# A change to a kernel

A Trainium2 kernel in Tile for eight cores. Each change is traced through the code before it is run; then its result is given, and at the end why.

## The inputs

From the reference program:

~~~python
kernel_name = 'mk_adaln_d1_jaxref_r8_02c83b'
~~~

The reference program's inputs, by name, type and shape, before any split over the cores:

~~~text
L0_attn_x: bfloat16 [2, 512, 512]
L0_attn_wq: bfloat16 [512, 4096]
L0_attn_wk: bfloat16 [512, 1024]
L0_attn_wv: bfloat16 [512, 1024]
L0_attn_wo: bfloat16 [4096, 512]
L0_ffn_w12: bfloat16 [1024, 512]
L0_ffn_b12: bfloat16 [1024]
L0_ffn_w3: bfloat16 [512, 512]
L0_ffn_b3: bfloat16 [512]
L0_c: bfloat16 [2, 512]
L0_wmod: bfloat16 [512, 3072]
~~~

## The kernel

This version passes the check below.

~~~python
from contextlib import ExitStack
import numpy as np
import ml_dtypes
import concourse.bass as bass
import concourse.tile as tile
from concourse import mybir
from concourse.libnrt import (
    CoreAddress,
    get_dma_mask_from_physical,
    logical_to_physical_core_id,
)
BF = mybir.dt.bfloat16
F32 = mybir.dt.float32
ACT = mybir.ActivationFunctionType
OP = mybir.AluOpType
AX = mybir.AxisListType
ENG = mybir.EngineType
GROUP = ("core_b", "hbm")
ORDER = """
K1@0 K0@1 rawK1 m1K1 Q2@2 m2K1 rawK0 daK1 m2K0 Q1@0 dbK1 m1K0 rawQ2 daK0 m1Q2 Q0@1 dbK0 m2Q2 rawQ1 daQ2 m1Q1 Q5@2 dbQ2
m2Q1 rawQ0 daQ1 m2Q0 Q3@0 dbQ1 m1Q0 rawQ5 daQ0 m1Q5 Q6@1 m2Q5 dbQ0 rawQ3 daQ5 m1Q3 S022@0 m2Q3 dbQ5 Q4@2 rawQ6 tt022
daQ3 m1Q6 ex022 dbQ3 S012@1 m2Q6 S032@2 tt012 rawQ4 S011@0 gb daQ6 Q7@0 tt032 ex012 dbQ6 rc022 m2Q4 ex032 S031@1 pn022
rc012 m1Q4 S030@2 V3@1 tt011 rawQ7 pn012 rc032 tt030 daQ4 ex011 V1@2 ve3 pn032 m1Q7 S020@0 S033@2 ve1 rc011 tt031 V2@0
ex030 dbQ4 m2Q7 pn011 S131@1 ex031 rc030 tt033 daQ7 ve2 rc031 tt020 dbQ7 ex033 S112@2 tt131 pn031 S132@0 ex020 V0@1
rc033 tt132 pn030 ex131 S130@1 rc020 tt112 pn033 ex132 tt130 S133@0 S013@2 pn020 T031@0 ve0 rc131 tt133 ex130 Xtr
S023@1 go pn131 rc132 tt023 S010@0 ex133 M@2 pn132 rc130 tt013 ex023 te031 pn130 S111@1 T030@1 ex013 rc133 tt010 pn133
tt111 S021@2 Mag S120@0 te030 ex010 S110@1 T131@0 ex112 rc013 rc023 rc010 T130@1 tt021 pn013 ex111 pn023 tt110 W03@0
ex021 rc112 rc111 te131 pn010 ta130 pn112 S113@2 rc021 Msg T010@0 pn111 tt113 oe03 S101@1 Mm W13@1 pn021 tt101 ex113
Mb tt120 ex110 S123@2 rc113 S121@1 te010 oe13 pn113 S102@0 T020@1 ex120 rc110 tt102 W01@0 pn110 tt123 Ma S122@0 ex101
rc120 tt121 Mtr T110@0 pn120 ex123 rc101 tt122 S001@2 S100@1 O3@1 pn101 ex121 rc123 te110 pn123 ex122 rc121 tt001
pn121 te020 ex102 ex001 rc122 rc102 tt100 S002@0 pn122 oe01 S103@2 T021@0 rc001 tt002 S000@1 W11@2 tt103 ex100 pn001
te021 pn102 ex002 T121@1 tt000 rc100 S003@0 ex103 T120@0 rc002 pn100 te121 ex000 pn002 W02@0 rc103 tt003 oe11 te120
pn103 ex003 T100@1 rc000 W12@2 oe02 pn000 rc003 te100 pn003 W10@0 oe12 T000@0 O1@2 oe10 te000 pm3 G1 snd3 G2 G3 W00@2
G4 O2@0 G0 oe00 pm1 snd1 O0a@1 pm2 snd2 O0b@0 pm0 snd0 pm0b snd0b
"""
SWAP_BY_DMA = ('K0', 'K1', 'Q0', 'Q1', 'Q2', 'Q3', 'Q4', 'Q5', 'Q6', 'Q7')
NT = 512
HD = 128
def input_shard_spec():
    return {
        "L0_attn_x": ("core_a", None, None),
        "L0_attn_wq": (None, GROUP),
        "L0_attn_wk": (None, GROUP),
        "L0_attn_wv": (None, GROUP),
        "L0_attn_wo": (GROUP, None),
        "L0_c": ("core_a", None),
        "L0_ffn_w12": (("core_a", "core_b", "hbm"), None),
        "L0_ffn_w3": (("core_a", "core_b", "hbm"), None),
    }
def _rope_tables():
    theta, factor, hi_ff, lo_ff, orig = 500000.0, 8.0, 4.0, 1.0, 1024
    inv = 1.0 / theta ** (np.arange(0, HD, 2, dtype=np.float64) / HD)
    wavelen = 2.0 * np.pi / inv
    low_wl, high_wl = orig / lo_ff, orig / hi_ff
    smooth = (orig / wavelen - lo_ff) / (hi_ff - lo_ff)
    scaled = np.where(wavelen > low_wl, inv / factor, inv)
    mid = (wavelen <= low_wl) & (wavelen >= high_wl)
    scaled = np.where(mid, (1 - smooth) * inv / factor + smooth * inv, scaled).astype(np.float32)
    freqs = np.arange(NT, dtype=np.float32)[:, None] * scaled[None, :]
    cos, sin = np.cos(freqs).T, np.sin(freqs).T
    cos_t = np.concatenate([cos, cos], axis=0)
    sin_t = np.concatenate([sin, -sin], axis=0)
    return cos_t.astype(ml_dtypes.bfloat16), sin_t.astype(ml_dtypes.bfloat16)
def kernel(tc, ins, outs):
    nc = tc.nc
    x_d = ins["L0_attn_x"]
    wq_d, wk_d, wv_d, wo_d = (ins["L0_attn_w" + n] for n in "qkvo")
    w12_d, b12_d, w3_d, b3_d = (ins["L0_ffn_" + n] for n in ("w12", "b12", "w3", "b3"))
    c_d, wmod_d = ins["L0_c"], ins["L0_wmod"]
    out_d = outs[0]
    pid = nc.sync.partition_id()
    cos_np, sin_np = _rope_tables()
    eye = np.eye(128, dtype=ml_dtypes.bfloat16)
    tri = np.where(np.tril(np.ones((128, 128), dtype=bool)), 0.0, -1e30).astype(ml_dtypes.bfloat16)
    ca_np = np.concatenate([eye, np.roll(eye, 64, axis=1)], axis=1)
    cb_np = np.concatenate([cos_np, sin_np, tri], axis=1)
    ca_d = nc.inline_tensor(ca_np, name="consts_a")
    cb_d = nc.inline_tensor(cb_np, name="consts_b")
    with ExitStack() as st:
        cp = st.enter_context(tc.sbuf_pool(name="const", bufs=1))
        wp = st.enter_context(tc.sbuf_pool(name="work", bufs=3))
        psum = st.enter_context(tc.psum_pool(name="psum", bufs=1))
        early = ExitStack()
        ep = early.enter_context(tc.sbuf_pool(name="prologue", bufs=1))
        early.enter_context(tc.manual_schedule(engines={ENG.PE, ENG.SP, ENG.DVE, ENG.Activation, ENG.Pool}))
        def bank(kind, slot, name):
            if kind == "t":
                return psum.tile([128, 1024], BF, name=name, tag=f"t{slot}")
            return psum.tile([128, 512], F32, name=name, tag=f"{kind}{slot}")
        wz = cp.tile([128, 512], BF, name="wz")
        nc.vector.memset(wz[:], 0.0)
        def warm(n, slot):
            t = bank("s", slot, "warm")
            for _ in range(n):
                nc.tensor.matmul(t[:], lhsT=wz[:, 0:128], rhs=wz[:], start=True, stop=True)
        c_sb = cp.tile([128, 4], BF, name="c_sb")
        nc.gpsimd.dma_start(out=c_sb[:], in_=c_d[0].rearrange("(p k) -> p k", k=4))
        x_sb = ep.tile([128, 4, 512], BF, name="x_sb")
        for t, q in ((0, nc.sync), (1, nc.scalar), (2, nc.sync), (3, nc.sync)):
            q.dma_start(out=x_sb[:, t, :], in_=x_d[0][t * 128 : (t + 1) * 128, :])
        consts_a = cp.tile([128, 256], BF, name="consts_a")
        nc.scalar.dma_start(out=consts_a[:], in_=ca_d[:, :])
        ident, perm = consts_a[:, 0:128], consts_a[:, 128:256]
        wmod = ep.tile([128, 4, 1024], BF, name="wmod")
        wmod_v = wmod_d.rearrange("(p k) n -> p k n", k=4)
        for j, q in ((0, nc.sync), (1, nc.scalar)):
            q.dma_start(out=wmod[:, :, j * 512 : (j + 1) * 512], in_=wmod_v[:, :, j * 512 : (j + 1) * 512])
        w12_sb = ep.tile([128, 512], BF, name="w12_sb")
        nc.sync.dma_start(out=w12_sb[:], in_=w12_d[:, :])
        w3_sb = ep.tile([64, 512], BF, name="w3_sb")
        nc.sync.dma_start(out=w3_sb[:], in_=w3_d[:, :])
        wk = cp.tile([128, 4, 256], BF, name="wk")
        nc.sync.dma_start(out=wk[:], in_=wk_d.rearrange("(k p) n -> p k n", p=128))
        cs = cp.tile([128, 1024], BF, name="cs")
        nc.sync.dma_start(out=cs[:], in_=cb_d[:, 0:1024])
        cos_t, sin_t = cs[:, 0:512], cs[:, 512:1024]
        wq = [cp.tile([128, 4, 512], BF, name=f"wq{j}") for j in range(2)]
        wq_v = wq_d.rearrange("(k p) n -> p k n", p=128)
        nc.sync.dma_start(out=wq[0][:], in_=wq_v[:, :, 0:512])
        mask = cp.tile([128, 512], BF, name="mask")
        nc.gpsimd.memset(mask[:, 0:384], 0.0)
        nc.sync.dma_start(out=mask[:, 384:512], in_=cb_d[:, 1024:1152])
        wv = cp.tile([128, 4, 256], BF, name="wv")
        nc.sync.dma_start(out=wv[:], in_=wv_d.rearrange("(k p) n -> p k n", p=128))
        nc.sync.dma_start(out=wq[1][:], in_=wq_v[:, :, 512:1024])
        blk = pid % 4
        wmb = cp.tile([128, 4, 4, 128], BF, name="wmb")
        wo = cp.tile([128, 8, 512], BF, name="wo")
        b12 = cp.tile([128, 1024], BF, name="b12")
        nc.gpsimd.memset(b12[:], 0.0)
        b3 = cp.tile([128, 512], BF, name="b3")
        xm = cp.tile([128, 512], BF, name="xm")
        def load_gate_weights():
            nc.gpsimd.memset(wmb[0:1, 0, 0, 0:1], 0.0)
            for j, sec in enumerate((2, 5, 3, 4)):
                nc.sync.dma_start(out=wmb[:, :, j, :], in_=wmod_v[:, :, bass.ds(blk * 128 + sec * 512, 128)])
        def load_output_weights():
            nc.gpsimd.memset(wo[0:1, 0, 0:1], 0.0)
            nc.sync.dma_start(out=wo[:], in_=wo_d.rearrange("(h p) n -> p h n", p=128))
            nc.sync.dma_start(out=b12[0:1, :], in_=b12_d[:].unsqueeze(0))
            nc.sync.dma_start(out=b3[:], in_=b3_d[:].unsqueeze(0).broadcast_to([128, 512]))
            nc.sync.dma_start(out=xm[:], in_=x_d[0][bass.ds(blk * 128, 128), :])
        halves = cp.tile([128, 4], F32, name="halves")
        nc.gpsimd.memset(halves[:], -0.5)
        ones = cp.tile([128, 128], BF, name="ones")
        nc.gpsimd.memset(ones[:], 1.0)
        mean = cp.tile([128, 128], BF, name="mean")
        nc.gpsimd.memset(mean[:], 1.0 / 128)
        gath = [cp.tile([128, 2, 3, 256], BF, name=f"gath{p}") for p in range(2)]
        gath4 = cp.tile([128, 512], BF, name="gath4")
        stats = cp.tile([128, 4, 6], F32, name="stats")
        mv = cp.tile([128, 4, 2], F32, name="mv")
        rstd = cp.tile([128, 4], F32, name="rstd")
        xh = ep.tile([128, 4, 512], BF, name="xh")
        th = cp.tile([128, 4], F32, name="th")
        ch = cp.tile([128, 4], F32, name="ch")
        sc = cp.tile([128, 4], BF, name="sc")
        scb = cp.tile([128, 4, 128], BF, name="scb")
        mod1 = cp.tile([128, 8], F32, name="mod1")
        def rstd_pair(t0, between):
            for t in (t0, t0 + 1):
                nc.vector.bn_aggr(mv[:, t, :], stats[:, t, :])
            between()
            nc.vector.tensor_scalar(rstd[:, t0 : t0 + 2], mv[:, t0 : t0 + 2, 1], 1e-5, None, OP.add)
            nc.gpsimd.tensor_tensor(rstd[:, t0 : t0 + 2], rstd[:, t0 : t0 + 2], halves[:, 0:2], OP.pow)
        def normalize(t):
            nc.vector.tensor_scalar(xh[:, t, :], x_sb[:, t, :], mv[:, t, 0:1], rstd[:, t : t + 1], OP.subtract, OP.mult)
        mod_ps = {}
        def mod_cols(slot, base):
            t = mod_ps[slot] = bank("mm", slot // 4, "mod_ps")
            for j in range(4):
                for k in range(4):
                    nc.tensor.matmul(
                        t[:, j : j + 1],
                        lhsT=wmod[:, k, base + j * 128 : base + (j + 1) * 128],
                        rhs=sc[:, k : k + 1],
                        start=(k == 0),
                        stop=(k == 3),
                    )
        pts = [bank("t", j, "hT_ps") for j in range(2)]
        def transpose_x(t):
            for k in range(4):
                nc.tensor.transpose(
                    pts[k // 2][:, (k % 2) * 512 + t * 128 : (k % 2) * 512 + (t + 1) * 128], xh[:, t, k * 128 : (k + 1) * 128], ident
                )
        warm(14, 0)
        nc.vector.bn_stats(stats[:, 0, :], x_sb[:, 0, :])
        nc.vector.bn_stats(stats[:, 1, :], x_sb[:, 1, :])
        nc.vector.bn_stats(stats[:, 2, :], x_sb[:, 2, :])
        nc.scalar.activation(out=th[:], in_=c_sb[:], func=ACT.Tanh, scale=0.5)
        rstd_pair(0, lambda: nc.vector.tensor_scalar(ch[:], c_sb[:], 0.5, None, OP.mult))
        nc.vector.bn_stats(stats[:, 3, :], x_sb[:, 3, :])
        rstd_pair(2, lambda: nc.vector.scalar_tensor_tensor(sc[:], th[:], 1.0, ch[:], OP.add, OP.mult))
        nc.scalar.activation(out=scb[:], in_=sc[:].unsqueeze(2).broadcast_to([128, 4, 128]), func=ACT.Copy)
        for t in range(4):
            normalize(t)
        transpose_x(0)
        mod_cols(4, 512)
        for t in (1, 2, 3):
            transpose_x(t)
        mod_cols(0, 0)
        nc.vector.tensor_scalar(mod1[:, 4:8], mod_ps[4][:, 0:4], 1.0, None, OP.add)
        nc.vector.tensor_copy(out=mod1[:, 0:4], in_=mod_ps[0][:, 0:4])
        hT = [cp.tile([128, 512], BF, name=f"hT{k}") for k in range(4)]
        for k in range(4):
            src = pts[k // 2][:, (k % 2) * 512 : (k % 2 + 1) * 512]
            if k < 2:
                nc.vector.tensor_scalar(hT[k][:], src, mod1[:, 4 + k : 5 + k], mod1[:, k : k + 1], OP.mult, OP.add)
            else:
                nc.scalar.activation(out=hT[k][:], in_=src, func=ACT.Identity, scale=mod1[:, 4 + k : 5 + k], bias=mod1[:, k : k + 1])
        mine_w = cp.tile([128, 768], BF, name="mine_w")
        wt_bank = bank("mm", 2, "wT_ps")[:].bitcast(BF)
        wt_ps = [wt_bank[:, 0:512], wt_bank[:, 512:1024]]
        for k in range(4):
            nc.tensor.transpose(wt_ps[0][:, k * 128 : (k + 1) * 128], w12_sb[:, k * 128 : (k + 1) * 128], ident)
        for k in range(4):
            nc.tensor.transpose(wt_ps[1][:, k * 64 : (k + 1) * 64], w3_sb[:, k * 128 : (k + 1) * 128], ident[0:64, 0:64])
        nc.vector.tensor_copy(out=mine_w[:, 0:512], in_=wt_ps[0])
        nc.vector.tensor_scalar(mine_w[:, 512:768], wt_ps[1][:, 0:256], 0.5, None, OP.mult)
        early.close()
        lp = st.enter_context(tc.sbuf_pool(name="late", bufs=1))
        st.enter_context(tc.manual_schedule(engines={ENG.PE, ENG.SP, ENG.DVE, ENG.Activation, ENG.Pool}))
        qT = [cp.tile([128, 512], BF, name=f"qT{h}") for h in range(8)]
        kT = [cp.tile([128, 512], BF, name=f"kT{h}") for h in range(2)]
        v_sb = [cp.tile([128, 256], BF, name=f"v{t}") for t in range(4)]
        op = {}
        live = {}
        def define(name):
            def wrap(fn):
                op[name] = fn
                return fn
            return wrap
        def head(h, dst, w, col, scale):
            @define(h)
            def _(slot):
                acc = live["acc" + h] = bank("mm", slot, "qk_ps")
                for k in (0, 2, 1, 3):
                    nc.tensor.matmul(acc[:], lhsT=w[:, k, col : col + 128], rhs=hT[k][:], start=(k == 0), stop=(k == 3))
            @define("raw" + h)
            def _():
                raw = live["raw" + h] = wp.tile([128, 512], BF, name="raw", tag="raw", bufs=4)
                nc.scalar.activation(out=raw[:], in_=live["acc" + h][:], func=ACT.Copy, scale=scale)
            def times_cos(eng):
                m1 = dst
                if h not in SWAP_BY_DMA:
                    m1 = live["m1" + h] = wp.tile([128, 512], BF, name="m1", tag="m1", bufs=4)
                eng.tensor_tensor(m1[:], live["raw" + h][:], cos_t, OP.mult)
            op["m1" + h] = lambda: times_cos(nc.vector)
            op["g1" + h] = lambda: times_cos(nc.gpsimd)
            @define("m2" + h)
            def _():
                m2 = live["m2" + h] = wp.tile([128, 512], BF, name="m2", tag="m2", bufs=5)
                nc.vector.tensor_mul(m2[:], live["raw" + h][:], sin_t)
            def swap_add(a, b):
                nc.gpsimd.dma_start(out=dst[a : a + 64, :], in_=live["m2" + h][b : b + 64, :], accum_op=OP.add)
            op["da" + h] = lambda: swap_add(0, 64)
            op["db" + h] = lambda: swap_add(64, 0)
            @define("F" + h)
            def _(slot):
                r = live["r" + h] = bank("mm", slot, "rope_ps")
                nc.tensor.matmul(r[:], lhsT=ident, rhs=live["m1" + h][:], start=True, stop=False)
                nc.tensor.matmul(r[:], lhsT=perm, rhs=live["m2" + h][:], start=False, stop=True)
            @define("re" + h)
            def _():
                nc.scalar.activation(out=dst[:], in_=live["r" + h][:], func=ACT.Copy)
        for kv in range(2):
            head(f"K{kv}", kT[kv], wk, kv * 128, HD ** -0.5)
        for h in range(8):
            head(f"Q{h}", qT[h], wq[h // 4], (h % 4) * 128, 1.0)
        def v_block(t):
            @define(f"V{t}")
            def _(slot):
                acc = live[f"V{t}"] = bank("mm", slot, "v_ps")
                for k in range(4):
                    nc.tensor.matmul(
                        acc[:, 0:256], lhsT=hT[k][:, t * 128 : (t + 1) * 128], rhs=wv[:, k, :], start=(k == 0), stop=(k == 3)
                    )
            @define(f"ve{t}")
            def _():
                nc.scalar.activation(out=v_sb[t][:], in_=live[f"V{t}"][:, 0:256], func=ACT.Copy)
        for t in range(4):
            v_block(t)
        oT = {}
        def scores(kv, i, hh):
            n = (i + 1) * 128
            key = f"{kv}{i}{hh}"
            @define("S" + key)
            def _(slot):
                s = live["s" + key] = bank("s", slot, "s_ps")
                nc.tensor.matmul(s[:, 0:n], lhsT=qT[kv * 4 + hh][:, i * 128 : n], rhs=kT[kv][:, 0:n], start=True, stop=True)
            @define("tt" + key)
            def _():
                sm = live["sm" + key] = wp.tile([128, n], F32, name="sm", tag=f"sm{i}", bufs=(8, 6, 4, 3)[i])
                nm = live["nm" + key] = wp.tile([128, 1], F32, name="nm", tag="nm", bufs=32)
                nc.vector.tensor_tensor_reduce(
                    out=sm[:],
                    in0=live["s" + key][:, 0:n],
                    in1=mask[:, 512 - n : 512],
                    scale=-1.0,
                    scalar=3e38,
                    op0=OP.add,
                    op1=OP.min,
                    accum_out=nm[:],
                )
            @define("ex" + key)
            def _():
                p = live["p" + key] = wp.tile([128, n], BF, name="p", tag=f"p{i}", bufs=(8, 5, 4, 4)[i])
                ssum = live["ssum" + key] = wp.tile([128, 1], F32, name="ssum", tag="ssum", bufs=32)
                nc.scalar.activation(
                    out=p[:], in_=live["sm" + key][:], func=ACT.Exp, bias=live["nm" + key][:], scale=-1.0, accum_out=ssum[:]
                )
            @define("rc" + key)
            def _():
                rs = live["rs" + key] = wp.tile([128, 1], F32, name="rs", tag="rs", bufs=32)
                nc.vector.reciprocal(rs[:], live["ssum" + key][:])
            @define("pn" + key)
            def _():
                q = live["pn" + key] = wp.tile([128, n], BF, name="pn", tag=f"pn{i}", bufs=8)
                nc.gpsimd.tensor_scalar(q[:], live["p" + key][:], live["rs" + key][:], 1.0, OP.mult, OP.mult)
        def turn(kv, i, g):
            key = f"{kv}{i}{g}"
            m = min(2, i + 1 - 2 * g)
            @define("T" + key)
            def _(slot):
                pt = live["pt" + key] = bank("t", slot, "pT_ps")
                for j in range(m):
                    c0 = (2 * g + j) * 128
                    for hh in range(4):
                        nc.tensor.transpose(
                            pt[:, j * 512 + hh * 128 : j * 512 + (hh + 1) * 128], live[f"pn{kv}{i}{hh}"][:, c0 : c0 + 128], ident
                        )
            def evacuate(on_act):
                pT = live["pT" + key] = wp.tile([128, m * 512], BF, name="pT", tag=f"pT{m}", bufs=4)
                if on_act:
                    nc.scalar.activation(out=pT[:], in_=live["pt" + key][:, 0 : m * 512], func=ACT.Copy)
                else:
                    nc.vector.tensor_copy(out=pT[:], in_=live["pt" + key][:, 0 : m * 512])
            op["te" + key] = lambda: evacuate(False)
            op["ta" + key] = lambda: evacuate(True)
        def weigh(kv, i):
            @define(f"W{kv}{i}")
            def _(slot):
                acc = live[f"o{kv}{i}"] = bank("mm", slot, "o_ps")
                for j in range(i + 1):
                    pT = live[f"pT{kv}{i}{j // 2}"]
                    off = (j % 2) * 512
                    nc.tensor.matmul(
                        acc[:], lhsT=v_sb[j][:, kv * 128 : (kv + 1) * 128], rhs=pT[:, off : off + 512], start=(j == 0), stop=(j == i)
                    )
            @define(f"oe{kv}{i}")
            def _():
                o = oT[kv, i] = wq[kv][:, i, :]
                nc.scalar.activation(out=o, in_=live[f"o{kv}{i}"][:], func=ACT.Copy)
        for kv in range(2):
            for i in range(4):
                for hh in range(4):
                    scores(kv, i, hh)
                for g in range((i + 2) // 2):
                    turn(kv, i, g)
                weigh(kv, i)
        recv = [cp.tile([128, 4, 256], BF, name=f"recv{h}") for h in range(2)]
        wT = cp.tile([128, 8, 768], BF, name="wT")
        gall = cp.tile([128, 8, 512], BF, name="gall")
        cc = st.enter_context(
            tc.collective(replica_groups=[list(range(8))], shared_outs=[recv[0][:], recv[1][:], *(g[:] for g in gath), gath4[:], wT[:], gall[:]], sems=9)
        )
        sem_w, sem_m, sem_r0, sem_r1, *sems_y = cc.sems
        @define("Xtr")
        def _():
            cc.remote_dma_broadcast_einops(wT[:], mine_w[:], remote_sem=sem_w, repeat="R p f -> S p R f")
            cc.wait_inc(sem_w, 16, acquire=[wT[:]])
        gm = lp.tile([128, 4, 512], BF, name="gm")
        mine_g = cp.tile([128, 512], BF, name="mine_g")
        sgn = cp.tile([128, 256], F32, name="sgn")
        mag = cp.tile([128, 256], F32, name="mag")
        @define("M")
        def _(slot):
            g_ps = live["M"] = bank("mm", slot, "g_ps")
            for k in range(4):
                nc.tensor.matmul(g_ps[:], lhsT=scb[:, k, :], rhs=wmb[:, k, :, :], start=(k == 0), stop=(k == 3))
        op["gb"] = load_gate_weights
        op["go"] = load_output_weights
        op["Msg"] = lambda: nc.vector.tensor_scalar(sgn[:], live["M"][:, 0:256], 0.0, 0.5, OP.is_ge, OP.subtract)
        op["Ma"] = lambda: nc.scalar.activation(out=mine_g[:, 256:384], in_=live["M"][:, 256:384], func=ACT.Copy)
        op["Mb"] = lambda: nc.vector.tensor_scalar(mine_g[:, 384:512], live["M"][:, 384:512], 1.0, None, OP.add)
        op["Mag"] = lambda: nc.scalar.activation(out=mag[:], in_=live["M"][:, 0:256], func=ACT.Abs, scale=2.0)
        op["Mm"] = lambda: nc.vector.scalar_tensor_tensor(mine_g[:, 0:256], mag[:], 0.5, sgn[:], OP.max, OP.mult)
        @define("Mtr")
        def _():
            cc.remote_dma_broadcast_einops(gall[:], mine_g[:], remote_sem=sem_m, repeat="R p f -> S p R f")
            cc.wait_inc(sem_m, 16, acquire=[gall[:]])
            nc.sync.dma_start(out=gm[:], in_=gall[:].rearrange("p (b r) n -> p b r n", b=2)[:, bass.ds(pid // 4, 1), :, :])
        def send(arm, to, out_ap, in_ap, sem):
            me = arm.logical % 8
            phys = logical_to_physical_core_id(arm.logical - me + to, arm.node_id_4)
            dst = CoreAddress.from_physical(phys)
            cc.remote_dma(
                out_ap,
                in_ap,
                remote_sem=sem,
                pid=dst.pnc,
                routing_id=dst.rid,
                dma_engine_mask=get_dma_mask_from_physical(arm.pa.phys, phys),
            )
        def project_out(i, name, c0, w, kind):
            part = live[f"part{i}"]
            @define("O" + name)
            def _(slot):
                acc = live["O" + name] = bank(kind, slot, "pj_ps")
                for kv in range(2):
                    for h in range(4):
                        nc.tensor.matmul(
                            acc[:, 0:w],
                            lhsT=oT[kv, i][:, h * 128 : (h + 1) * 128],
                            rhs=wo[:, kv * 4 + h, c0 : c0 + w],
                            start=(kv == 0 and h == 0),
                            stop=(kv == 1 and h == 3),
                        )
        def gate_and_send(i, name, src, c0, w):
            part = live[f"part{i}"]
            @define("pm" + name)
            def _():
                nc.vector.tensor_mul(
                    part[:, c0 : c0 + w].rearrange("p (s n) -> p s n", n=128),
                    live["O" + src][:, 0:w].rearrange("p (s n) -> p s n", n=128),
                    gm[:, c0 // 128 : (c0 + w) // 128, 0:128],
                )
            @define("snd" + name)
            def _():
                for arm in tc.SwitchCoreId([ENG.Pool], n=128):
                    me = arm.logical % 8
                    for p in range(c0 // 256, (c0 + w) // 256):
                        send(arm, (me & 4) | i, recv[p][:, me % 4, :], part[:, p * 256 : (p + 1) * 256], (sem_r0, sem_r1)[p])
        for i in range(4):
            live[f"part{i}"] = lp.tile([128, 512], BF, name=f"part{i}")
        for i in range(1, 4):
            project_out(i, str(i), 0, 512, "mm" if i > 1 else "s")
            gate_and_send(i, str(i), str(i), 0, 512)
        project_out(0, "0a", 0, 256, "s")
        project_out(0, "0b", 256, 256, "s")
        gate_and_send(0, "0", "0a", 0, 256)
        gate_and_send(0, "0b", "0b", 256, 256)
        V = nc.vector
        gb3 = lp.tile([128, 512], F32, name="gb3")
        w3g = lp.tile([128, 4, 8, 64], BF, name="w3g")
        gb = gm[:, :, 128:256]
        def fold_gate(m):
            nc.vector.tensor_tensor(
                w3g[:, m, :, :].rearrange("p (s r) n -> p s r n", s=4),
                wT[:, :, 512 + m * 64 : 512 + (m + 1) * 64].rearrange("p (s r) n -> p s r n", s=4),
                gb.rearrange("p s (r n) -> p s r n", r=2),
                OP.mult,
            )
        op["G0"] = lambda: V.tensor_tensor(gb3[:].rearrange("p (s n) -> p s n", s=4), gb, b3[:].rearrange("p (s n) -> p s n", s=4), OP.mult)
        for m in range(4):
            op[f"G{m + 1}"] = lambda m=m: fold_gate(m)
        for tok in ORDER.split():
            name, _, slots = tok.partition("@")
            op[name](*slots)
        x1 = [bank("mm", q, "rs_ps") for q in (1, 2)]
        uv = [bank("mm", 0, "f_ps")]
        filler = bank("s", 2, "filler")
        uv += [bank("s", q, "f_ps") for q in (1, 0)]
        pt = [bank("t", q, "h2_ps")[:].bitcast(F32) for q in range(2)]
        uv.append(filler)
        def bias(q):
            for m in range(2):
                r = q * 2 + m
                nc.tensor.matmul(uv[q][:, m * 128 : (m + 1) * 128], lhsT=b12[:, r * 128 : (r + 1) * 128], rhs=ones[:], start=(m == 0), stop=False)
        for p in range(2):
            nc.tensor.matmul(x1[p][:, 0:256], lhsT=ident, rhs=xm[:, p * 256 : (p + 1) * 256], start=True, stop=False)
        for p in range(2):
            cc.wait_inc((sem_r0, sem_r1)[p], 64, acquire=[recv[p][:]])
            for s in range(4):
                nc.tensor.matmul(x1[p][:, 0:256], lhsT=ident, rhs=recv[p][:, s, :], start=False, stop=(s == 3))
        for q in range(4):
            bias(q)
        for p in range(2):
            for j in range(2):
                nc.tensor.matmul(
                    pt[p][:, j * 128 : (j + 1) * 128], lhsT=gm[:, 2 * p + j, 256:384], rhs=mean[:], start=(j == 0), stop=False
                )
        for _ in range(10):
            nc.tensor.matmul(uv[3][:, 0:256], lhsT=wz[:, 0:128], rhs=wz[:, 0:256], start=False, stop=False)
        stats2 = lp.tile([128, 2, 6], F32, name="stats2")
        mv2 = cp.tile([128, 2], F32, name="mv2")
        rstd2 = cp.tile([128, 1], F32, name="rstd2")
        for p in range(2):
            nc.vector.bn_stats(stats2[:, p, :], x1[p][:, 0:256])
        nc.vector.bn_aggr(mv2[:], stats2[:])
        nc.vector.tensor_scalar(rstd2[:], mv2[:, 1:2], 1e-5, None, OP.add)
        nc.gpsimd.tensor_tensor(rstd2[:], rstd2[:], halves[:, 0:1], OP.pow)
        xc = [lp.tile([128, 256], F32, name=f"xc{p}") for p in range(2)]
        for p in range(2):
            nc.vector.scalar_tensor_tensor(
                xc[p][:].rearrange("p (s n) -> p s n", n=128),
                x1[p][:, 0:256].rearrange("p (s n) -> p s n", n=128),
                mv2[:, 0:1],
                gm[:, 2 * p : 2 * p + 2, 384:512],
                OP.subtract,
                OP.mult,
            )
        xh2 = [lp.tile([128, 256], BF, name=f"xh2_{p}") for p in range(2)]
        h2T = [lp.tile([128, 256], BF, name=f"h2T{p}") for p in range(2)]
        nc.vector.tensor_scalar(xh2[0][:], xc[0][:], rstd2[:], None, OP.mult)
        nc.vector.tensor_scalar(xh2[1][:], xc[1][:], rstd2[:], None, OP.mult)
        for p in range(2):
            for j in range(2):
                nc.tensor.matmul(
                    pt[p][:, j * 128 : (j + 1) * 128], lhsT=xh2[p][:, j * 128 : (j + 1) * 128], rhs=ident, start=False, stop=(j == 1)
                )
        nc.vector.tensor_copy(out=h2T[0][:], in_=pt[0][:, 0:256])
        nc.scalar.activation(out=h2T[1][:], in_=pt[1][:, 0:256], func=ACT.Copy)
        xb = [lp.tile([128, 256], F32, name=f"xb{p}") for p in range(2)]
        for p in range(2):
            nc.vector.tensor_add(xb[p][:], gb3[:, p * 256 : (p + 1) * 256], x1[p][:, 0:256])
        for q in range(4):
            for m in range(2):
                for k in range(4):
                    nc.tensor.matmul(
                        uv[q][:, m * 128 : (m + 1) * 128],
                        lhsT=wT[:, q * 2 + m, k * 128 : (k + 1) * 128],
                        rhs=h2T[k // 2][:, (k % 2) * 128 : (k % 2 + 1) * 128],
                        start=False,
                        stop=(m == 1 and k == 3),
                    )
        tg = [lp.tile([128, 256], F32, name=f"tg{q}") for q in range(2)]
        sg = [lp.tile([128, 256], F32, name=f"sglu{q}") for q in range(2)]
        x4 = [lp.tile([128, 256], BF, name=f"x4_{q}") for q in range(2)]
        for q in range(2):
            nc.scalar.activation(out=tg[q][:], in_=uv[q][:, 0:256], func=ACT.Tanh, scale=0.5)
            nc.vector.scalar_tensor_tensor(sg[q][:], tg[q][:], 1.0, uv[q][:, 0:256], OP.add, OP.mult)
        for q in range(2):
            nc.vector.tensor_mul(x4[q][:], sg[q][:], uv[2 + q][:, 0:256])
        y = lp.tile([128, 512], BF, name="y")
        y_ps = [bank("mm", q, "y_ps") for q in (1, 2)]
        for p in range(2):
            for m in range(4):
                nc.tensor.matmul(
                    y_ps[p][:, 0:256],
                    lhsT=x4[m // 2][:, (m % 2) * 128 : (m % 2 + 1) * 128],
                    rhs=w3g[:, m, p * 4 : (p + 1) * 4, :],
                    start=(m == 0),
                    stop=(m == 3),
                )
            nc.vector.tensor_add(y[:, p * 256 : (p + 1) * 256], y_ps[p][:, 0:256], xb[p][:])
        def half(p):
            return y[:, p * 256 : (p + 1) * 256]
        for p in range(2):
            for arm in tc.SwitchCoreId([ENG.Pool], n=128):
                me = arm.logical % 8
                if me in (1, 2, 3):
                    send(arm, 0, gath[p][:, 0, me - 1, :], half(p), sems_y[p])
                elif me > 4 and p == 1:
                    for h in range(2):
                        send(arm, 0, gath[h][:, 1, me - 5, :], half(h), sems_y[2 + h])
                elif me == 4 and p == 1:
                    send(arm, 0, gath4[:], y[:], sems_y[4])
                elif me == 0:
                    cc.wait_inc(sems_y[p], 3 * 16, acquire=[gath[p][:, 0, :, :]])
                    if p == 1:
                        for h in range(2):
                            cc.wait_inc(sems_y[2 + h], 3 * 8, acquire=[gath[h][:, 1, :, :]])
                        cc.wait_inc(sems_y[4], 8, acquire=[gath4[:]])
        out_v = out_d.rearrange("b (s p) d -> p b s d", p=128)
        def store(p, b):
            nc.sync.dma_start(out=out_v[:, b, 1:4, p * 256 : (p + 1) * 256], in_=gath[p][:, b, :, :])
        with tc.If(pid == 0):
            store(0, 0)
            store(0, 1)
            nc.sync.dma_start(out=out_v[:, 0, 0, :], in_=y[:])
            store(1, 0)
            store(1, 1)
            nc.sync.dma_start(out=out_v[:, 1, 0, :], in_=gath4[:])
~~~

## The check

Each version is built for the chip and then run in the instruction-level simulator with its race detector on. The run must end, and the outputs must be finite and agree with the reference within bounds. A version can fail by a data race, a semaphore race, a deadlock, NaN or inf, wrong values, a read of memory that it has not written, or a refusal by the build. The simulator fills memory that was never written with NaN and refuses most reads of bytes that still belong to an earlier tile. Tile gives a tile its slot at its first write; tiles of one tag take their slots in the order in which the code first writes them, while other ready work may be reordered; a deadlock over slots is found when the kernel is built.

## Change 1, to the kernel above

~~~diff
--- before.py
+++ after.py
@@ -362,9 +362,10 @@
         wT = cp.tile([128, 8, 768], BF, name="wT")
         gall = cp.tile([128, 8, 512], BF, name="gall")
         cc = st.enter_context(
-            tc.collective(replica_groups=[list(range(8))], shared_outs=[recv[0][:], recv[1][:], *(g[:] for g in gath), gath4[:], wT[:], gall[:]], sems=9)
+            tc.collective(replica_groups=[list(range(8))], shared_outs=[recv[0][:], recv[1][:], *(g[:] for g in gath), gath4[:], wT[:], gall[:]], sems=10)
         )
-        sem_w, sem_m, sem_r0, sem_r1, *sems_y = cc.sems
+        sem_w, sem_m, sem_r0, sem_r1, sem_sent, *sems_y = cc.sems
+        sent = [0] * 8
         @define("Xtr")
         def _():
             cc.remote_dma_broadcast_einops(wT[:], mine_w[:], remote_sem=sem_w, repeat="R p f -> S p R f")
@@ -394,13 +395,16 @@
             me = arm.logical % 8
             phys = logical_to_physical_core_id(arm.logical - me + to, arm.node_id_4)
             dst = CoreAddress.from_physical(phys)
+            mask = get_dma_mask_from_physical(arm.pa.phys, phys)
+            sent[me] += bin(mask).count("1")
             cc.remote_dma(
                 out_ap,
                 in_ap,
                 remote_sem=sem,
                 pid=dst.pnc,
                 routing_id=dst.rid,
-                dma_engine_mask=get_dma_mask_from_physical(arm.pa.phys, phys),
+                dma_engine_mask=mask,
+                local_sem=sem_sent,
             )
         def project_out(i, name, c0, w, kind):
             part = live[f"part{i}"]
@@ -562,6 +566,9 @@
                         for h in range(2):
                             cc.wait_inc(sems_y[2 + h], 3 * 8, acquire=[gath[h][:, 1, :, :]])
                         cc.wait_inc(sems_y[4], 8, acquire=[gath4[:]])
+                if p == 1:
+                    sources = [live[f"part{i}"][:] for i in range(4)] + [y[:]]
+                    cc.wait_inc(sem_sent, sent[me], acquire_for_writing=sources, block_collective=True)
         out_v = out_d.rearrange("b (s p) d -> p b s d", p=128)
         def store(p, b):
             nc.sync.dma_start(out=out_v[:, b, 1:4, p * 256 : (p + 1) * 256], in_=gath[p][:, b, :, :])
~~~

### Trace

1. The hunks, in order.
 - Hunk 1: `sems=9` becomes `sems=10`. `sem_sent` is unpacked fifth, ahead of `*sems_y`. A Python list `sent = [0] * 8` is added.
 - Hunk 2: in `send`, the engine mask is named, `sent[me] += bin(mask).count("1")` runs, and `local_sem=sem_sent` is passed to `cc.remote_dma`.
 - Hunk 3: inside the last `SwitchCoreId` loop, at `p == 1`, every arm gains `cc.wait_inc(sem_sent, sent[me], acquire_for_writing=sources, block_collective=True)`. Its sources are `part0..part3` and `y`.
 No PSUM bank, pool tag, tile shape or DMA access pattern changes.

2. Semaphore unpacking. Ten semaphores less five named ones leave five in `sems_y`, indices 0..4. The uses are `sems_y[p]` (0, 1), `sems_y[2 + h]` (2, 3) and `sems_y[4]`. Before the change, nine less four also left five. No index is shifted, and the Trainium skill's SBUF and PSUM space is untouched.

3. Names at the wait. `live["part0".."part3"]` are filled by the loop `for i in range(4): live[f"part{i}"] = lp.tile(...)`, before the final section. `y` is defined as `lp.tile([128, 512], BF, name="y")` before the loop. The wait's comprehension uses `i` only in its own scope. All five tiles are written first: the parts by `pm1`, `pm2`, `pm3`, `pm0` and `pm0b`, and `y` by two `tensor_add` calls. No unwritten operand enters.

4. What does one core really send through `send` in the `snd` operations? `snd1`, `snd2` and `snd3` have `c0=0, w=512`, so `range(0, 2)` gives two sends each, six in all. `snd0` has `c0=0, w=256`, so p=0; `snd0b` has `c0=256, w=256`, so p=1. That makes eight sends per core, each to `(me & 4) | i`, within its own group of four.

5. What does each send add to a semaphore? The receiver waits `cc.wait_inc((sem_r0, sem_r1)[p], 64, ...)` for four senders, so a send inside a group of four is worth 16. For the last gather, `3 * 16` is awaited from cores 1..3, and `3 * 8` and `8` from cores 5..7 and 4. A send across groups is therefore worth 8. These constants match a mask with 16 bits set inside the group and 8 across. The builder's rule for `local_sem` is not printed. Taken as one increment per engine in the mask, which is how the Trainium skill's DMA page describes engines counting completion, the real local total follows.
 - Core 1: 8 × 16 + 2 × 16 = 160.
 - Core 0: 8 × 16 = 128, with no send in the last loop.
 - Core 5: 8 × 16 + 2 × 8 = 144.
 - Core 4: 8 × 16 + 8 = 136.

6. Does `sent[me]` hold those totals when the wait is traced? `sent` is host state, altered whenever the Python body of an arm is traced, whichever core will later execute that arm. The loop is `for arm in tc.SwitchCoreId([ENG.Pool], n=128)`, and the body reduces with `me = arm.logical % 8`. It also rebases with `arm.logical - me + to`. Both are meaningful only if `arm.logical` runs beyond 7. With n=128 there are sixteen groups of eight, so each value of `me` is visited by sixteen arms.

7. Run the first `snd` loop, `snd3`, by hand for `me = 1`. Arm 1 makes two sends, so `sent[1]` = 32. Arm 9 has `me` = 1 again, so `sent[1]` = 64. A middle arm, logical 65, is the ninth with `me` = 1, giving 288. The last, logical 121, gives 512. Only one of these arms is executed by any one core, and its semaphore rises by 32. After `snd3`, `snd1`, `snd2`, `snd0` and `snd0b`, `sent[1]` is 16 × 128 = 2048, where the core itself has issued 128.

8. The last loop, p=0: each arm with `me in (1, 2, 3)` adds 16, so sixteen arms take `sent[1]` to 2304. At p=1, arm 1 adds 16 and then traces its wait with 2320. Arm 9 traces its wait with 2336, and arm 121 with 2560. The core that runs arm 1 can reach only 160. Does any line reset the list per arm or index it by `arm.logical`? The only assignments are `sent = [0] * 8` and the `+=`, so the excess stands.

9. Core 0 as a second case. It makes no send in the last loop, so its wait asks for 16 × 128 = 2048 against 128. Core 4 at its first arm asks for 2048 + 8 = 2056 against 136. Every one of the eight cores falls short by more than a factor of ten. Could another writer raise `sem_sent`? It is passed only as `local_sem` in `send`; the two `remote_dma_broadcast_einops` calls name only `sem_w` and `sem_m`. The shortfall is not filled.

10. Would the answer differ if the mask held another number of bits? The factor of sixteen comes from the number of arms, not from the mask. A local increment equal to the population count leaves the ratio unchanged. A fixed 16 per send across the groups alters only cores 4 to 7, by at most 16. Only an enumeration yielding a single group of eight arms would make the counts fit, and `n=128` together with `% 8` speaks against that.

11. Order and races on the new semaphore. Each core has one wait at the end, after all its sends on Pool, for an intended full total. A full-total wait is not met early by a partial mix of increments, so a semaphore race is not what shows. No write of `part` or `y` follows the wait; the stores only read `y`. Core 0's stores into the output come after `cc.wait_inc` on the gathers, unaltered.

12. What follows the wait? Pool on each core stands at `wait_inc(sem_sent, ...)`. Tile's kernel-tail drain and barrier need Pool to finish, and no later instruction raises `sem_sent`. The run cannot end. Whether the builder itself refuses a wait value above 2000 is not printed; that remains a smaller possibility.

13. Weighing. Space, indices, operand names and the `sems_y` split all close. The one fault is the host-side counter accumulated over sixteen arms per `me`, so each core waits for about sixteen times what it increments. It is met on every schedule, so the forecast is a hang at the new wait on `sem_sent`. The main uncertainties are how many arms `SwitchCoreId` yields and an unseen builder check on the collective wait.

Verdict before the run: it deadlocks (chance of passing: 15 in 100).

### Result

The version deadlocked.

~~~text
concourse.bass_interp.DeadlockException: Deadlock detected!
 Core 4 deadlocked waiting for Sem105 (collective_4_88), sem=136 is_ge 2560 in instruction I-7138
 Core 4 deadlocked waiting for Sem97 (barrier_Pool_Activation_PE_DVE_SP_release), sem=0 is_ge 1 in instruction I-5074
~~~

## Trying a fix

Steps 6 to 9 found it: `sent[me]` sums sixteen arms. The message's 136 is core 4's real total; its 2560 is step 8's largest count, from arms 121 to 123, while step 9 gives core 4's arm 2056. Counting must be per `arm.logical`.

~~~diff
--- before.py
+++ after.py
@@ -366,5 +366,5 @@
         )
         sem_w, sem_m, sem_r0, sem_r1, sem_sent, *sems_y = cc.sems
-        sent = [0] * 8
+        sent = [0] * 128
         @define("Xtr")
         def _():
@@ -397,5 +397,5 @@
             dst = CoreAddress.from_physical(phys)
             mask = get_dma_mask_from_physical(arm.pa.phys, phys)
-            sent[me] += bin(mask).count("1")
+            sent[arm.logical] += bin(mask).count("1")
             cc.remote_dma(
                 out_ap,
@@ -569,5 +569,5 @@
                 if p == 1:
                     sources = [live[f"part{i}"][:] for i in range(4)] + [y[:]]
-                    cc.wait_inc(sem_sent, sent[me], acquire_for_writing=sources, block_collective=True)
+                    cc.wait_inc(sem_sent, sent[arm.logical], acquire_for_writing=sources, block_collective=True)
         out_v = out_d.rearrange("b (s p) d -> p b s d", p=128)
         def store(p, b):
~~~

Each arm now waits for its own sends: 128 for core 0, 160 for cores 1 to 3, 136 for core 4, 144 for cores 5 to 7. The value 136 confirms one increment per mask bit. The totals still differ, so the end relies on the join padding every core up to 160 after its own Pool wait. A padding fault that the first count hid is the main risk; no space or operand changes. Chance of passing: 82 in 100.

The patched version passed the check.

The run confirms that the per-arm counts can be reached and that unequal totals over the arms do no harm here. It printed no semaphore value: the only total measured is core 4's 136, in the message of the first run. The patched version was not run on a chip. The patch cures the fault: each arm still waits for its own sends before `part0` to `part3` and `y` count as free. It gives up nothing of the change, and no other printed line counts sends on the host.

## Why change 1 failed

The deciding rule is that in a loop like this `tc.SwitchCoreId([ENG.Pool], n=128)` every arm is traced while a core executes one, so a host total summed in its body must be kept per arm or by an equivalent. It comes from the code's arithmetic; the join's largest count explains only the value in the message. Before the change the waits took constants and no send had a `local_sem`.

Likely Pool stays at its own arm's `block_collective=True` wait, so the join's padding never comes; the message does not name the engine of I-7138. A chip should hang too, since an arm's sends cannot meet its own count and the padding comes only behind that wait; not run.

The trace in hindsight. The forecast was right, by the right cause. Steps 6 to 8 decided it, and their 2048, 2304 and 2560 recount correctly.

Step 12, "no later instruction raises `sem_sent`", is false: the join pads an arm up to the largest count. The padding comes behind the arm's unmet wait, so the hang stands. Step 9, "The shortfall is not filled", holds only for the arm's own wait; its 2056 is arm 4's count, and the message reports the join's.

Step 5 took `local_sem` to gain one per mask bit; the semaphore's value bears it out for core 4, and the patched version, which ends with counts built on that rule, agrees. Step 6 inferred sixteen arms per `me`; 2560 bears that out. The builder refusal doubted in step 12 did not occur.

To carry over. When the count of a wait on a `local_sem` is summed in Python inside a `SwitchCoreId` body, check that each arm's wait takes only what that arm adds, by an index per arm or an equivalent, because every arm is traced and a core executes one.
